# A change to a kernel

A Trainium2 kernel in Tile for eight cores. Each change is traced through the code before it is run; then its result is given, and at the end why.

## The inputs

From the reference program:

~~~python
kernel_name = 'mk_sandwich_d1_jaxref_r2_dba93c'
_drawn_inputs = setup_float32
def setup_float32(seed: int=0):
    np.random.seed(seed)
    _w = jnp.asarray
    def _L0_attn_setup():
        import math
        import jax, jax.numpy as jnp
        import numpy as np
        B, S, D, H = (2, 1024, 512, 16)
        HD = D // H
        key = jax.random.key(0)
        k1, k2, k3 = jax.random.split(key, 3)
        h = jax.random.normal(k1, (B, S, D), dtype=jnp.float32)
        Wqvk = jax.random.normal(k2, (D, 3 * D), dtype=jnp.float32) * (1.0 / math.sqrt(D))
        Wo = jax.random.normal(k3, (D, D), dtype=jnp.float32) * (1.0 / math.sqrt(D))
        return {'h': h, 'Wqvk': Wqvk, 'Wo': Wo}
    _L0_attn_in = _L0_attn_setup()
    def _L0_ffn_setup():
        import jax, jax.numpy as jnp
        import numpy as np
        B, S, D_MODEL, D_FF = (4, 1024, 512, 2048)
        def _quantum_transform(hidden, theta, w_real, w_imag):
            imag = w_imag * jnp.sin(theta + hidden * 0.1)
            quantum_phase = jnp.cos(theta) * w_real + jnp.sin(theta) * w_imag
            return hidden + quantum_phase * imag * 0.1
        key = jax.random.key(0)
        ks = jax.random.split(key, 8)
        return {'x': jax.random.normal(ks[0], (B, S, D_MODEL), dtype=jnp.float32), 'W1': jax.random.normal(ks[1], (D_MODEL, D_FF), dtype=jnp.float32) * (1.0 / np.sqrt(D_MODEL)), 'b1': jnp.zeros((D_FF,), dtype=jnp.float32), 'quantum_phases': jax.random.normal(ks[2], (D_FF,), dtype=jnp.float32) * (2.0 * np.pi), 'quantum_weights_real': jax.random.normal(ks[3], (D_FF,), dtype=jnp.float32) * 0.1, 'quantum_weights_imag': jax.random.normal(ks[4], (D_FF,), dtype=jnp.float32) * 0.1, 'W2': jax.random.normal(ks[5], (D_FF, D_MODEL), dtype=jnp.float32) * (1.0 / np.sqrt(D_FF)), 'b2': jnp.zeros((D_MODEL,), dtype=jnp.float32)}
    _L0_ffn_in = _L0_ffn_setup()
    _d = {'L0_attn_h': _L0_attn_in['h'], 'L0_attn_Wqvk': _L0_attn_in['Wqvk'], 'L0_attn_Wo': _L0_attn_in['Wo'], 'L0_ffn_W1': _L0_ffn_in['W1'], 'L0_ffn_b1': _L0_ffn_in['b1'], 'L0_ffn_quantum_phases': _L0_ffn_in['quantum_phases'], 'L0_ffn_quantum_weights_real': _L0_ffn_in['quantum_weights_real'], 'L0_ffn_quantum_weights_imag': _L0_ffn_in['quantum_weights_imag'], 'L0_ffn_W2': _L0_ffn_in['W2'], 'L0_ffn_b2': _L0_ffn_in['b2']}
    _x0 = _d['L0_attn_h']
    _d['L0_attn_h'] = jax.random.normal(jax.random.fold_in(jax.random.key(0), 1), (8, 1024, 512), dtype=_x0.dtype)
    del _x0
    return _d
def setup_float32(seed=0):
    import zlib
    import numpy as np
    out = dict(_drawn_inputs(seed))
    spreads = {'L0_ffn_b1': (0.0, 0.1), 'L0_ffn_b2': (0.0, 0.1)}
    factors = {'L0_ffn_quantum_phases': 8.0,
     'L0_ffn_quantum_weights_real': 39.4,
     'L0_ffn_quantum_weights_imag': 8.0}
    for name, (base, spread) in spreads.items():
        noise = np.random.default_rng([zlib.crc32(name.encode()), seed]).standard_normal(out[name].shape)
        drawn = base * np.exp(spread * noise) if base else spread * noise
        out[name] = jnp.asarray(drawn.astype(out[name].dtype))
    for name, factor in factors.items():
        out[name] = (out[name] * factor).astype(out[name].dtype)
    return out
def setup_inputs():
    return {k: jnp.asarray(v).astype(jnp.bfloat16) for k, v in setup_float32(0).items()}
~~~

## The kernel

This version passes the check below.

~~~python
import math
import concourse.bass as bass
import concourse.tile as tile
from concourse import mybir
from concourse.kernels.custom_comms.operand import get_peer_info
from concourse.libnrt import PhysicalAddress, logical_to_physical_core_id
BF = mybir.dt.bfloat16
F32 = mybir.dt.float32
F16 = mybir.dt.float16
ACT = mybir.ActivationFunctionType
ALU = mybir.AluOpType
S, D, H, HD, FF = 1024, 512, 16, 32, 2048
NT = S // 128
NK = D // 128
NF = FF // 128
EPS = 1e-5
SCALE = 1.0 / math.sqrt(D)
TWO_PI = 6.283185
I32, I16 = mybir.dt.int32, mybir.dt.int16
TURN = 65536.0
LIMIT = 60.0
def input_shard_spec():
    return {"L0_attn_h": (("core_a", "core_b", "hbm"), None, None)}
def kernel(tc, ins, outs):
    nc = tc.nc
    out = outs[0]
    x_d = ins["L0_attn_h"]
    with (
        tc.sbuf_pool(name="const", bufs=1) as cp,
        tc.sbuf_pool(name="act", bufs=1) as ap,
        tc.sbuf_pool(name="work", bufs=2) as wp,
        tc.sbuf_pool(name="small", bufs=6) as sp,
        tc.psum_pool(name="ps", bufs=1) as pp,
    ):
        E = mybir.EngineType
        x = ap.tile([128, NT, D], BF, name="x")
        xv = x_d[0].rearrange("(t p) d -> p t d", p=128)
        wq, wv, wk = (cp.tile([128, NK, D], BF, name=n) for n in ("wq", "wv", "wk"))
        wqv = ins["L0_attn_Wqvk"].rearrange("(k p) n -> p k n", p=128)
        wo = cp.tile([128, NK, D], BF, name="wo")
        w1 = cp.tile([128, NK, FF], BF, name="w1")
        w2 = cp.tile([128, NF, D], BF, name="w2")
        vecs = cp.tile([64, 128], BF, name="vecs")
        b2 = cp.tile([128, D], BF, name="b2")
        for t in range(4):
            (nc.sync, nc.scalar)[t % 2].dma_start(out=x[:, t, :], in_=xv[:, t, :])
        nc.sync.dma_start(out=wv[:], in_=wqv[:, :, D : 2 * D])
        nc.scalar.dma_start(out=wk[:], in_=wqv[:, :, 2 * D :])
        nc.sync.dma_start(out=wq[:], in_=wqv[:, :, 0:D])
        nc.sync.dma_start(out=x[:, 4:8, :], in_=xv[:, 4:8, :])
        for i, n in enumerate(
            ("L0_ffn_quantum_phases", "L0_ffn_quantum_weights_real", "L0_ffn_quantum_weights_imag", "L0_ffn_b1")
        ):
            nc.sync.dma_start(out=vecs[16 * i : 16 * i + 16, :], in_=ins[n].rearrange("(t p) -> t p", p=128))
        nc.sync.dma_start(out=wo[:], in_=ins["L0_attn_Wo"].rearrange("(k p) n -> p k n", p=128))
        nc.sync.dma_start(out=w1[:], in_=ins["L0_ffn_W1"].rearrange("(k p) n -> p k n", p=128))
        nc.sync.dma_start(out=w2[:], in_=ins["L0_ffn_W2"].rearrange("(k p) n -> p k n", p=128))
        nc.sync.dma_start(out=b2[:], in_=ins["L0_ffn_b2"][:].partition_broadcast(128))
        ident = cp.tile([128, 128], BF, name="ident")
        nc.vector.memset(ident[:], 1.0)
        nc.gpsimd.affine_select(
            out=ident[:], in_=ident[:], pattern=[[-1, 128]], compare_op=ALU.is_equal, fill=0.0, base=0, channel_multiplier=1
        )
        epst = cp.tile([128, 1], F32, name="epst")
        nc.vector.memset(epst[:], EPS)
        mhalf = cp.tile([128, 1], F32, name="mhalf")
        nc.vector.memset(mhalf[:], -0.5)
        v = ap.tile([128, NT, H, HD + 1], BF, name="v")
        nc.gpsimd.memset(v[:, :, :, HD : HD + 1], 1.0)
        rest = ap.tile([128, 4, D], BF, name="rest")
        nc.gpsimd.memset(rest[:], 0.0)
        o = ap.tile([128, NT, D], BF, name="o")
        warm = o[:, 0, :]
        nc.vector.memset(warm, 1.0)
        def mm_tile(dt=F32):
            t = pp.tile([128, 512], dt, name="mm", tag="mm", bufs=2)
            return t
        def low_half(i32):
            return i32.bitcast(I16).rearrange("p (n two) -> p n two", two=2)[:, :, 0]
        vt = cp.tile([128, 64], F32, name="vt")
        turns = cp.tile([128, 2, 16], F32, name="turns")
        amp = cp.tile([128, 16], F32, name="amp")
        ph, wr, wi, b1 = (vt[:, 16 * i : 16 * i + 16] for i in range(4))
        def consts():
            vt_ps = mm_tile(BF)
            nc.tensor.transpose(vt_ps[:, :64], vecs[:], ident[:64, :64])
            nc.vector.tensor_copy(vt[:], vt_ps[:, :64])
            for c in range(2):
                nc.vector.tensor_scalar(turns[:, c, :], ph, TURN / (2 * math.pi), c * TURN / 4, ALU.mult, ALU.add)
        def amplitudes():
            sc_i = cp.tile([128, 2, 16], I32, name="sc_i")
            nc.vector.tensor_copy(sc_i[:], turns[:])
            sc = cp.tile([128, 2, 16], F32, name="sc")
            sin = nc.scalar.activation(
                sc[:],
                low_half(sc_i[:].rearrange("p a b -> p (a b)")).rearrange("p (a b) -> p a b", a=2),
                ACT.Sin,
                scale=TWO_PI / TURN,
            )
            chain("sin", sin)
            tmp = cp.tile([128, 16], F32, name="tmp")
            nc.vector.tensor_mul(amp[:], sc[:, 1, :], wr)
            nc.vector.tensor_mul(tmp[:], sc[:, 0, :], wi)
            nc.vector.tensor_add(amp[:], amp[:], tmp[:])
            nc.vector.tensor_mul(amp[:], amp[:], wi)
            nc.vector.tensor_scalar(amp[:], amp[:], 0.1, None, ALU.mult)
        fill = []
        def add(cost, fn, label=None):
            fill.append((cost, fn, label))
        def capture(fn):
            at = len(fill)
            fn()
            items = fill[at:]
            del fill[at:]
            return items
        credit = [0.0]
        def run(budget):
            credit[0] += budget
            while fill and credit[0] > 0.5 * fill[0][0]:
                cost, fn, _ = fill.pop(0)
                fn()
                credit[0] -= cost
            if not fill:
                credit[0] = 0.0
        def need(label):
            while any(l == label for _, _, l in fill):
                fill.pop(0)[1]()
        def moments(src):
            st = sp.tile([128, 6], F32, name="st")
            nc.vector.bn_stats(st[:], src)
            mv = sp.tile([128, 2], F32, name="mv")
            nc.vector.bn_aggr(mv[:], st[:])
            return mv
        def stats(src):
            mv = moments(src)
            rs = sp.tile([128, 1], F32, name="rs")
            ve = sp.tile([128, 1], F32, name="ve")
            nc.gpsimd.tensor_scalar(ve[:], mv[:, 1:2], EPS, None, ALU.add)
            nc.gpsimd.tensor_tensor(rs[:], ve[:], mhalf[:], ALU.pow)
            return mv, rs
        def stats_sqrt(src):
            mv = moments(src)
            rs = sp.tile([128, 1], F32, name="rs")
            chain("sqrt", nc.scalar.activation(rs[:], mv[:, 1:2], ACT.Sqrt, bias=epst[:]))
            nc.vector.reciprocal(rs[:], rs[:])
            return mv, rs
        def normed(src, mv, rs, name, on_act=False):
            xn = wp.tile([128, D], BF, name=name, tag=name, bufs=2 if name == "yn" else 4)
            if on_act:
                nm = sp.tile([128, 1], F32, name="nm")
                nc.gpsimd.tensor_scalar(nm[:], mv[:, 0:1], rs[:], -1.0, ALU.mult, ALU.mult)
                nc.scalar.activation(xn[:], src, ACT.Identity, bias=nm[:], scale=rs[:])
            else:
                nc.vector.tensor_scalar(xn[:], src, mv[:, 0:1], rs[:], ALU.subtract, ALU.mult)
            return xn
        def transp(src, dst, on_act=False):
            ps = mm_tile(BF)
            for k in range(NK):
                nc.tensor.transpose(ps[:, k * 128 : k * 128 + 128], src[:, k * 128 : k * 128 + 128], ident[:])
            (nc.scalar.copy if on_act else nc.vector.tensor_copy)(dst, ps[:].rearrange("p (k n) -> p k n", k=NK))
        def matmuls(pairs, evac, label=None):
            def group():
                ps = mm_tile()
                for n, (lhsT, rhs) in enumerate(pairs):
                    nc.tensor.matmul(
                        ps[:], lhsT() if callable(lhsT) else lhsT, rhs, start=n == 0, stop=n == len(pairs) - 1
                    )
                evac(ps)
            add(265 * len(pairs), group, label)
        xnT = [ap.tile([128, NK, 512], BF, name=f"xnT{g}", tag=f"xnT{g}", bufs=1) for g in range(2)]
        qT = ap.tile([128, 4, S], BF, name="qT", tag="wide0", bufs=1)
        kT = ap.tile([128, 4, S], BF, name="kT", tag="wide1", bufs=1)
        def ln1(g):
            out = []
            for t in range(4):
                src = x[:, g * 4 + t, :]
                xn = normed(src, *(stats if g else stats_sqrt)(src), "xa")
                out.append(lambda xn=xn, t=t: transp(xn, xnT[g][:, :, t * 128 : t * 128 + 128], g == 0))
            return out
        top = cp.tile([128, 2, 4, 2], F32, name="top")
        def proj_qk(g, hg):
            c = hg * 128
            def evac(ps, n, dst):
                row = dst[:, hg, g * 512 : g * 512 + 512]
                (nc.scalar.copy if g == 0 and hg == 0 else nc.vector.tensor_copy)(row, ps[:])
                nc.vector.tensor_reduce(
                    out=top[:, n, hg, g : g + 1], in_=row, axis=mybir.AxisListType.X, op=ALU.max, apply_absolute_value=True
                )
            for n, (w, dst) in enumerate(((wk, kT), (wq, qT))):
                matmuls(
                    [(w[:, k, c : c + 128], xnT[g][:, k, :]) for k in range(NK)],
                    lambda ps, n=n, dst=dst: evac(ps, n, dst),
                    f"qk{g}{hg}",
                )
        def proj_v(g, t):
            matmuls(
                [(xnT[g][:, k, t * 128 : t * 128 + 128], wv[:, k, :]) for k in range(NK)],
                lambda ps: nc.scalar.copy(v[:, g * 4 + t, :, 0:HD], ps[:].rearrange("p (h e) -> p h e", h=H)),
                f"v{g}",
            )
        prev = {}
        def chain(kind, inst):
            if prev.get("kind", kind) != kind:
                prev["wall"] = prev["last"]
            if "wall" in prev:
                tc.add_manual_dep(
                    inst.ins,
                    prev["wall"].ins.name,
                    mybir.DependencyInfo(mybir.DependencyClass.NoSync, mybir.DependencyReason.DATA),
                    reason="few table switches",
                )
            prev["kind"], prev["last"] = kind, inst
        def scores(unit):
            n = len(unit)
            pt = wp.tile([128, 4, 512], BF, name="pt", tag="pt", bufs=6)
            pss = [pp.tile([128, 2, 512], F32, name="scp", tag="scp", bufs=3) for _ in range(2)]
            for c, (i, hg, tb) in enumerate(unit):
                for j in range(4):
                    nc.tensor.matmul(
                        pss[j // 2][:, j % 2, c * 128 : c * 128 + 128],
                        kT[32 * j : 32 * j + 32, hg, tb * 128 : tb * 128 + 128],
                        qT[32 * j : 32 * j + 32, hg, i * 128 : i * 128 + 128],
                        start=True,
                        stop=True,
                    )
            for half in range(2):
                ex = nc.scalar.activation(
                    pt[:, 2 * half : 2 * half + 2, : n * 128], pss[half][:, :, : n * 128], ACT.Exp, scale=SCALE
                )
                chain("exp", ex)
            for c, (i, hg, tb) in enumerate(unit):
                if i == tb:
                    dg = pt[:, :, c * 128 : c * 128 + 128]
                    nc.gpsimd.affine_select(
                        out=dg, in_=dg, pattern=[[0, 4], [1, 128]], compare_op=ALU.is_ge, fill=0.0, base=0, channel_multiplier=-1
                    )
            return pt
        def attn_out(part, where):
            po = mm_tile()
            m = len(part)
            for n, (i, hg) in enumerate(part):
                for j in range(4):
                    for tb in range(i + 1):
                        pt, c = where[i, hg, tb]
                        nc.tensor.matmul(
                            po[:, n * 132 + j * 33 : n * 132 + j * 33 + 33],
                            pt[:, j, c * 128 : c * 128 + 128],
                            v[:, tb, hg * 4 + j, :],
                            start=tb == 0,
                            stop=tb == i,
                        )
            pv = po[:, : m * 132].rearrange("p (n h e) -> p n h e", n=m, h=4)
            rc = sp.tile([128, m, 4], F32, name="rc", tag=f"rc{m}")
            nc.vector.reciprocal(rc[:], pv[:, :, :, HD])
            i, hg = part[0]
            if m == 1 or part[1][1] == hg:
                dst = o[:, i : i + m, hg * 128 : hg * 128 + 128].rearrange("p n (h e) -> p n h e", h=4)
            else:
                dst = o[:, i, hg * 128 : (hg + m) * 128].rearrange("p (n h e) -> p n h e", n=m, h=4)
            nc.vector.tensor_mul(dst, pv[:, :, :, 0:HD], rc[:].unsqueeze(3).broadcast_to([128, m, 4, HD]))
        def attention(triples, before, budget, after):
            where = {}
            late = []
            pts = []
            count = {}
            for u in range(0, len(triples) + 8, 4):
                unit = triples[u : u + 4]
                if unit:
                    for tr in unit:
                        before(*tr)
                    pts.append(scores(unit))
                    for c, tr in enumerate(unit):
                        where[tr] = (pts[-1], c)
                    late.append([(i, hg) for i, hg, tb in unit if i == tb])
                if u >= 8:
                    done = late.pop(0)
                    while done:
                        m = 1
                        if len(done) > 1 and (done[1][0] == done[0][0]) != (done[1][1] == done[0][1]):
                            m = 2
                        part, done = done[:m], done[m:]
                        need(f"v{part[-1][0] // 4}")
                        attn_out(part, where)
                        for i, _ in part:
                            count[i] = count.get(i, 0) + 1
                            if count[i] == 4:
                                after(i, pts[u // 4 - 1 :])
                run(budget(unit))
        def range_check():
            best = cp.tile([128, 2, 4], F32, name="best")
            nc.vector.tensor_tensor(best[:], top[:, :, :, 0], top[:, :, :, 1], ALU.max)
            prod = cp.tile([128, 4], F32, name="prod")
            nc.vector.tensor_mul(prod[:], best[:, 0, :], best[:, 1, :])
            nc.vector.tensor_scalar(prod[:], prod[:], 1e30, None, ALU.min)
            pm = cp.tile([128, 4, 4], BF, name="pm")
            for j in range(4):
                nc.vector.tensor_scalar(pm[:, j, :], prod[:], heads[:, j : j + 1], None, ALU.mult)
            box.append(pm)
        box = []
        def range_flag():
            pm = box[0]
            ps = mm_tile()
            nc.tensor.matmul(ps[0:1, :16], v[:, 0, 0, HD : HD + 1], pm[:].rearrange("p a b -> p (a b)"), start=True, stop=True)
            big = cp.tile([1, 1], F32, name="big")
            nc.vector.reduce_max(out=big[:], in_=ps[0:1, :16], axis=mybir.AxisListType.X)
            flag = cp.tile([1, 1], I32, name="flag")
            nc.vector.tensor_scalar(flag[:], big[:], LIMIT / SCALE, None, ALU.is_gt)
            regs.append(nc.values_load(flag[:], min_val=0, max_val=1))
        regs = []
        future = cp.tile([128, 15 * 128], BF, name="future")
        heads = cp.tile([128, 4], F32, name="heads")
        def masks():
            nc.gpsimd.memset(heads[:], 1.0)
            nc.gpsimd.affine_select(
                out=heads[:], in_=heads[:], pattern=[[-32, 4]], compare_op=ALU.is_ge, fill=0.0, base=0, channel_multiplier=1
            )
            nc.gpsimd.affine_select(
                out=heads[:], in_=heads[:], pattern=[[32, 4]], compare_op=ALU.is_ge, fill=0.0, base=31, channel_multiplier=-1
            )
        slow = cp.tile([128, 3, S], BF, name="slow")
        slow_q = cp.tile([128, 128], BF, name="slow_q")
        def exact():
            nc.gpsimd.memset(future[:], -3e38)
            nc.gpsimd.affine_select(
                out=future[:],
                in_=future[:],
                pattern=[[1, 15 * 128]],
                compare_op=ALU.is_gt,
                fill=0.0,
                base=-896,
                channel_multiplier=-1,
            )
            sc = pp.tile([128, 2, 512], F32, name="scp", tag="scp", bufs=3)
            po = mm_tile()
            flat = sc[:].rearrange("p a b -> p (a b)")
            p, pT, ks = slow[:, 0, :], slow[:, 1, :], slow[:, 2, :]
            pw = po[:].bitcast(BF)
            with tc.For_i(0, NT) as i, tc.For_i(0, 4) as hg:
                nc.vector.tensor_copy(
                    slow_q[:], qT[:, bass.ds(hg, 1), bass.ds(i * 128, 128)].rearrange("p a b -> p (a b)")
                )
                nc.vector.tensor_copy(ks, kT[:, bass.ds(hg, 1), :].rearrange("p a b -> p (a b)"))
                for j in range(4):
                    rows = slice(32 * j, 32 * j + 32)
                    for g in range(2):
                        nc.tensor.matmul(
                            sc[:, g, :], slow_q[rows, :], ks[rows, g * 512 : g * 512 + 512], start=True, stop=False
                        )
                        nc.tensor.matmul(
                            sc[:, g, :], ident[:], future[:, bass.ds(i * -128 + 896 + g * 512, 512)], start=False, stop=True
                        )
                    mx = sp.tile([128, 1], F32, name="mx", tag="mx", bufs=1)
                    nc.vector.reduce_max(out=mx[:], in_=flat, axis=mybir.AxisListType.X)
                    nc.vector.tensor_scalar(mx[:], mx[:], -SCALE, None, ALU.mult)
                    nc.scalar.activation(p, flat, ACT.Exp, bias=mx[:], scale=SCALE)
                    for tb in range(NT):
                        nc.tensor.transpose(pw[:, tb * 128 : tb * 128 + 128], p[:, tb * 128 : tb * 128 + 128], ident[:])
                    nc.vector.tensor_copy(pT, pw)
                    for tb in range(NT):
                        vv = v[:, tb, bass.ds(hg * 4 + j, 1), :].rearrange("p a b -> p (a b)")
                        nc.tensor.matmul(
                            po[:, : HD + 1], pT[:, tb * 128 : tb * 128 + 128], vv, start=tb == 0, stop=tb == NT - 1
                        )
                    rc = sp.tile([128, 1], F32, name="rcs", tag="rcs", bufs=1)
                    nc.vector.reciprocal(rc[:], po[:, HD : HD + 1])
                    nc.vector.tensor_scalar(
                        o[:, bass.ds(i, 1), bass.ds(hg * 128 + j * 32, 32)].rearrange("p a b -> p (a b)"),
                        po[:, :HD],
                        rc[:],
                        None,
                        ALU.mult,
                    )
            nc.vector.tensor_copy(rest[:], o[:, 4:8, :])
            nc.vector.memset(qT[:], 0.0)
            nc.vector.memset(v[:, :, :, 0:HD], 0.0)
        def guard(live):
            with tc.If(regs[0] != 0, preferred_fallthrough_block=False):
                exact()
                for pt in live:
                    nc.vector.memset(pt[:], 1.0)
        x1 = mine = x
        x1nT = [ap.tile([128, NK, 512], BF, name=f"x1nT{g}", tag=f"xnT{1 + g}", bufs=1) for g in range(2)]
        def post_attn(i):
            box = []
            def tr():
                box.append(wp.tile([128, NK, 128], BF, name="oT"))
                transp(o[:, i, :], box[0][:], i == 7)
            def fin(ps):
                y = wp.tile([128, D], BF, name="y")
                (nc.scalar.copy if i == 7 else nc.vector.tensor_copy)(y[:], ps[:])
                fill.insert(min(len(fill), 1), (0, lambda: norm(y), None))
            def norm(y):
                yn = normed(y[:], *stats(y[:]), "yn")
                (nc.vector if i == 7 else nc.gpsimd).tensor_add(x1[:, i, :], yn[:], x[:, i, :])
                box.append(normed(x1[:, i, :], *stats(x1[:, i, :]), "xn"))
            mms = [(lambda k=k: box[0][:, k, :], wo[:, k, :]) for k in range(NK)]
            return (
                [(280, tr, None)],
                capture(lambda: matmuls(mms, fin)),
                [(280, lambda: transp(box[1], x1nT[i // 4][:, :, (i % 4) * 128 : (i % 4) * 128 + 128], i >= 4), None)],
            )
        wide = [
            [ap.tile([128, 8, 512], BF, name=f"hb{g}_{c}", tag=f"wide{c + 2 - 2 * g}", bufs=1) for c in range(2)]
            for g in range(2)
        ]
        hb = [[wide[g][f // 8][:, f % 8, :] for f in range(NF)] for g in range(2)]
        rr = [[ap.tile([128, 512], I32, name=f"rr{f}", tag=f"rr{f % 8}", bufs=2) for f in range(NF)] for g in range(2)]
        def ffn1(g, f):
            def evac(ps):
                if f < 12 if g == 0 else f % 4 == 3:
                    nc.vector.tensor_scalar(hb[g][f], ps[:], b1[:, f : f + 1], None, ALU.add)
                else:
                    nc.scalar.activation(hb[g][f], ps[:], ACT.Identity, bias=b1[:, f : f + 1])
                nc.gpsimd.tensor_scalar(
                    rr[g][f][:], hb[g][f], 0.1 * TURN / (2 * math.pi), turns[:, 0, f : f + 1], ALU.mult, ALU.add
                )
            matmuls([(w1[:, k, f * 128 : f * 128 + 128], x1nT[g][:, k, :]) for k in range(NK)], evac, f"ffn1{g}{f // 8}")
        def ffn_act(g, f):
            s = wp.tile([128, 512], BF, name="s", tag="s", bufs=3)
            sin = nc.scalar.activation(s[:], low_half(rr[g][f][:]), ACT.Sin, scale=TWO_PI / TURN)
            chain("sin", sin)
            nc.vector.tensor_scalar(s[:], s[:], amp[:, f : f + 1], None, ALU.mult)
            nc.vector.tensor_add(hb[g][f], s[:], hb[g][f])
            nc.vector.tensor_scalar(hb[g][f], hb[g][f], 0.0, None, ALU.max)
        acc = {}
        def ffn2(i, f0, f1):
            g, t = divmod(i, 4)
            if f0 == 0:
                acc[i] = mm_tile() if i == 3 else pp.tile([128, 512], F32, name="acc", tag="scp", bufs=3)
            ps = acc[i][:]
            for f in range(f0, f1):
                nc.tensor.matmul(
                    ps, hb[g][f][:, t * 128 : t * 128 + 128], w2[:, f, :], start=f == 0, stop=f == NF - 1
                )
            if f1 == NF:
                y = wp.tile([128, D], BF, name="y")
                nc.vector.tensor_add(y[:], ps, b2[:])
                yn = normed(y[:], *(stats_sqrt if i >= 4 else stats)(y[:]), "yn")
                nc.vector.tensor_add(mine[:, i, :], yn[:], x1[:, i, :])
                gather(i)
        every = [nc.dram_tensor(f"every{i}", [8, 128, D], BF) for i in range(NT)]
        ov = out.rearrange("b (t p) d -> p b t d", p=128)
        def gather(i):
            for arm in tc.SwitchCoreId([E.Pool, E.SP], n=512):
                rank = arm.logical % 8
                base = arm.logical - rank
                def pa_of(r):
                    return PhysicalAddress.from_phys(logical_to_physical_core_id(base + r, arm.node_id_4), node_id=arm.node_id_4)
                root = pa_of(0)
                if rank == 0:
                    if i == 0:
                        cc.wait_entry_barrier(synchronizes=[])
                    nc.sync.dma_start(out=ov[:, 0, i, :], in_=mine[:, i, :])
                    inc = sum(get_peer_info(pa_of(r), root).peer_dma_mask.bit_count() for r in range(1, 8))
                    cc.wait_inc(cc.sems[i], inc, acquire=[every[i][:]])
                    nc.sync.dma_start(
                        out=out[1:8, i * 128 : i * 128 + 128, :].rearrange("b t d -> b (t d)"),
                        in_=every[i][1:8].rearrange("b t d -> b (t d)"),
                    )
                else:
                    info = get_peer_info(arm.pa, root)
                    cc.remote_dma(
                        every[i][rank],
                        mine[:, i, :],
                        remote_sem=cc.sems[i],
                        pid=root.pnc,
                        routing_id=root.rid,
                        dma_engine_mask=info.peer_dma_mask,
                    )
        with (
            tc.collective(replica_groups=[list(range(8))], shared_outs=[e[:] for e in every], sems=NT) as cc,
            tc.manual_schedule(engines={E.PE}),
        ):
            ps = mm_tile()
            for _ in range(9):
                nc.tensor.matmul(ps[:], warm[:, :128], warm, start=True, stop=True)
            turn = ln1(0)
            turn[0]()
            for t in range(4):
                if t < 3:
                    turn[t + 1]()
                proj_v(0, t)
                run(1e9)
            proj_qk(0, 0)
            run(1e9)
            junk = sp.tile([128, 1], F32, name="junk", tag="mx", bufs=1)
            chain("exp", nc.scalar.activation(junk[:], epst[:], ACT.Exp))
            turn = ln1(1)
            with tc.block(schedule_with_timeline_sim=True):
                masks()
                proj_qk(0, 1)
                for fn in turn:
                    add(280, fn)
                proj_qk(0, 2)
                proj_qk(0, 3)
                add(60, consts)
                for hg in range(4):
                    proj_qk(1, hg)
                for t in range(4):
                    if t == 2:
                        add(20, range_check, "v1")
                    proj_v(1, t)
                add(20, range_flag, "v1")
                norms = {}
                def before(i, hg, tb):
                    need(f"qk{i // 4}{hg}")
                def after(i, live):
                    if i == 3:
                        need("v1")
                        guard(live)
                        post = [post_attn(n) for n in range(4)]
                        fill.extend(post[0][0])
                        for n in range(4):
                            if n < 3:
                                fill.extend(post[n + 1][0])
                            fill.extend(post[n][1])
                            add(300, lambda: None)
                        for n in range(4):
                            add(700, lambda: None)
                            fill.extend(post[n][2])
                        for f in range(NF):
                            ffn1(0, f)
                    elif i > 3:
                        nc.vector.tensor_add(o[:, i, :], o[:, i, :], rest[:, i - 4, :])
                        tr, mm, norms[i] = post_attn(i)
                        fill[2:2] = tr
                        fill[4:4] = mm
                triples = [(i, hg, tb) for hg in range(4) for i in range(4) for tb in range(i + 1)]
                triples += [(i, hg, tb) for i in range(4, NT) for hg in range(4) for tb in range(i + 1)]
                attention(triples, before, lambda unit: 1500 if unit and unit[0][0] < 4 else 950, after)
                run(1e9)
                amplitudes()
                for f in range(NF):
                    ffn_act(0, f)
            for f in range(0, NF, 4):
                for i in range(4):
                    ffn2(i, f, f + 4)
                    if f == 8 and i < 3:
                        norms[4 + i][0][1]()
                    if f == 12 and i == 0:
                        norms[7][0][1]()
            for f in range(NF):
                ffn1(1, f)
            run(1e9)
            for f in range(NF):
                ffn_act(1, f)
            for i in range(4, 8):
                ffn2(i, 0, NF)
~~~

## The check

Each version is built for the chip and then run in the instruction-level simulator with its race detector on. The run must end, and the outputs must be finite and agree with the reference within bounds. A version can fail by a data race, a semaphore race, a deadlock, NaN or inf, wrong values, a read of memory that it has not written, or a refusal by the build. The simulator fills memory that was never written with NaN and refuses most reads of bytes that still belong to an earlier tile. Tile gives a tile its slot at its first write; tiles of one tag take their slots in the order in which the code first writes them, while other ready work may be reordered; a deadlock over slots is found when the kernel is built.

## Change 1, to the kernel above

~~~diff
--- before.py
+++ after.py
@@ -19,6 +19,7 @@
 I32, I16 = mybir.dt.int32, mybir.dt.int16
 TURN = 65536.0
 LIMIT = 60.0
+NORM_DELAY = 3000
 def input_shard_spec():
     return {"L0_attn_h": (("core_a", "core_b", "hbm"), None, None)}
 def kernel(tc, ins, outs):
@@ -67,8 +68,7 @@
         nc.vector.memset(mhalf[:], -0.5)
         v = ap.tile([128, NT, H, HD + 1], BF, name="v")
         nc.gpsimd.memset(v[:, :, :, HD : HD + 1], 1.0)
-        rest = ap.tile([128, 4, D], BF, name="rest")
-        nc.gpsimd.memset(rest[:], 0.0)
+        x1 = mine = ap.tile([128, NT, D], BF, name="x1")
         o = ap.tile([128, NT, D], BF, name="o")
         warm = o[:, 0, :]
         nc.vector.memset(warm, 1.0)
@@ -107,12 +107,6 @@
         fill = []
         def add(cost, fn, label=None):
             fill.append((cost, fn, label))
-        def capture(fn):
-            at = len(fill)
-            fn()
-            items = fill[at:]
-            del fill[at:]
-            return items
         credit = [0.0]
         def run(budget):
             credit[0] += budget
@@ -123,8 +117,18 @@
             if not fill:
                 credit[0] = 0.0
         def need(label):
-            while any(l == label for _, _, l in fill):
-                fill.pop(0)[1]()
+            for item in [f for f in fill if f[2] == label]:
+                fill.remove(item)
+                item[1]()
+        def put(delay, cost, fn):
+            at = 0
+            while at < len(fill) and delay > 0:
+                delay -= fill[at][0]
+                at += 1
+            if delay > 0:
+                fill.insert(at, (delay, lambda: None, None))
+                at += 1
+            fill.insert(at, (cost, fn, None))
         def moments(src):
             st = sp.tile([128, 6], F32, name="st")
             nc.vector.bn_stats(st[:], src)
@@ -177,19 +181,14 @@
                 xn = normed(src, *(stats if g else stats_sqrt)(src), "xa")
                 out.append(lambda xn=xn, t=t: transp(xn, xnT[g][:, :, t * 128 : t * 128 + 128], g == 0))
             return out
-        top = cp.tile([128, 2, 4, 2], F32, name="top")
         def proj_qk(g, hg):
             c = hg * 128
-            def evac(ps, n, dst):
-                row = dst[:, hg, g * 512 : g * 512 + 512]
-                (nc.scalar.copy if g == 0 and hg == 0 else nc.vector.tensor_copy)(row, ps[:])
-                nc.vector.tensor_reduce(
-                    out=top[:, n, hg, g : g + 1], in_=row, axis=mybir.AxisListType.X, op=ALU.max, apply_absolute_value=True
-                )
-            for n, (w, dst) in enumerate(((wk, kT), (wq, qT))):
+            for w, dst in ((wk, kT), (wq, qT)):
                 matmuls(
                     [(w[:, k, c : c + 128], xnT[g][:, k, :]) for k in range(NK)],
-                    lambda ps, n=n, dst=dst: evac(ps, n, dst),
+                    lambda ps, dst=dst: (nc.scalar.copy if g == 0 and hg == 0 else nc.vector.tensor_copy)(
+                        dst[:, hg, g * 512 : g * 512 + 512], ps[:]
+                    ),
                     f"qk{g}{hg}",
                 )
         def proj_v(g, t):
@@ -235,6 +234,7 @@
                         out=dg, in_=dg, pattern=[[0, 4], [1, 128]], compare_op=ALU.is_ge, fill=0.0, base=0, channel_multiplier=-1
                     )
             return pt
+        rcs = cp.tile([128, NT, H], F32, name="rcs")
         def attn_out(part, where):
             po = mm_tile()
             m = len(part)
@@ -250,27 +250,29 @@
                             stop=tb == i,
                         )
             pv = po[:, : m * 132].rearrange("p (n h e) -> p n h e", n=m, h=4)
-            rc = sp.tile([128, m, 4], F32, name="rc", tag=f"rc{m}")
-            nc.vector.reciprocal(rc[:], pv[:, :, :, HD])
             i, hg = part[0]
+            if m == 1 or part[1][1] == hg:
+                rc = rcs[:, i : i + m, hg * 4 : hg * 4 + 4]
+            else:
+                rc = rcs[:, i, hg * 4 : (hg + m) * 4].rearrange("p (n h) -> p n h", n=m)
+            nc.vector.reciprocal(rc, pv[:, :, :, HD])
             if m == 1 or part[1][1] == hg:
                 dst = o[:, i : i + m, hg * 128 : hg * 128 + 128].rearrange("p n (h e) -> p n h e", h=4)
             else:
                 dst = o[:, i, hg * 128 : (hg + m) * 128].rearrange("p (n h e) -> p n h e", n=m, h=4)
-            nc.vector.tensor_mul(dst, pv[:, :, :, 0:HD], rc[:].unsqueeze(3).broadcast_to([128, m, 4, HD]))
+            nc.vector.tensor_mul(dst, pv[:, :, :, 0:HD], rc.unsqueeze(3).broadcast_to([128, m, 4, HD]))
         def attention(triples, before, budget, after):
             where = {}
             late = []
-            pts = []
             count = {}
             for u in range(0, len(triples) + 8, 4):
                 unit = triples[u : u + 4]
                 if unit:
                     for tr in unit:
                         before(*tr)
-                    pts.append(scores(unit))
+                    pt = scores(unit)
                     for c, tr in enumerate(unit):
-                        where[tr] = (pts[-1], c)
+                        where[tr] = (pt, c)
                     late.append([(i, hg) for i, hg, tb in unit if i == tb])
                 if u >= 8:
                     done = late.pop(0)
@@ -284,46 +286,32 @@
                         for i, _ in part:
                             count[i] = count.get(i, 0) + 1
                             if count[i] == 4:
-                                after(i, pts[u // 4 - 1 :])
+                                after(i)
                 run(budget(unit))
+        ok = cp.tile([128, 2, NT * H], BF, name="ok")
         def range_check():
-            best = cp.tile([128, 2, 4], F32, name="best")
-            nc.vector.tensor_tensor(best[:], top[:, :, :, 0], top[:, :, :, 1], ALU.max)
-            prod = cp.tile([128, 4], F32, name="prod")
-            nc.vector.tensor_mul(prod[:], best[:, 0, :], best[:, 1, :])
-            nc.vector.tensor_scalar(prod[:], prod[:], 1e30, None, ALU.min)
-            pm = cp.tile([128, 4, 4], BF, name="pm")
-            for j in range(4):
-                nc.vector.tensor_scalar(pm[:, j, :], prod[:], heads[:, j : j + 1], None, ALU.mult)
-            box.append(pm)
-        box = []
+            flat = rcs[:].rearrange("p a b -> p (a b)")
+            nc.vector.tensor_scalar(ok[:, 0, :], flat, math.exp(-LIMIT), None, ALU.is_ge)
+            nc.vector.tensor_scalar(ok[:, 1, :], flat, math.exp(LIMIT), None, ALU.is_le)
+            nc.vector.tensor_tensor(ok[:, 0, :], ok[:, 0, :], ok[:, 1, :], ALU.mult)
         def range_flag():
-            pm = box[0]
             ps = mm_tile()
-            nc.tensor.matmul(ps[0:1, :16], v[:, 0, 0, HD : HD + 1], pm[:].rearrange("p a b -> p (a b)"), start=True, stop=True)
-            big = cp.tile([1, 1], F32, name="big")
-            nc.vector.reduce_max(out=big[:], in_=ps[0:1, :16], axis=mybir.AxisListType.X)
+            nc.tensor.matmul(ps[0:1, :128], v[:, 0, 0, HD : HD + 1], ok[:, 0, :], start=True, stop=True)
+            least = cp.tile([1, 1], F32, name="least")
+            nc.vector.tensor_reduce(out=least[:], in_=ps[0:1, :128], axis=mybir.AxisListType.X, op=ALU.min)
             flag = cp.tile([1, 1], I32, name="flag")
-            nc.vector.tensor_scalar(flag[:], big[:], LIMIT / SCALE, None, ALU.is_gt)
-            regs.append(nc.values_load(flag[:], min_val=0, max_val=1))
-        regs = []
-        future = cp.tile([128, 15 * 128], BF, name="future")
-        heads = cp.tile([128, 4], F32, name="heads")
-        def masks():
-            nc.gpsimd.memset(heads[:], 1.0)
+            nc.vector.tensor_scalar(flag[:], least[:], 127.5, None, ALU.is_lt)
+            return flag
+        def exact():
+            work = [wp.tile([128, 4, 512], BF, name="pt", tag="pt", bufs=6) for _ in range(2)]
+            p, pT = (work[0][:, 2 * n : 2 * n + 2, :].rearrange("p a b -> p (a b)") for n in range(2))
+            future = work[1][:].rearrange("p a b -> p (a b)")[:, : 15 * 128]
+            slow_q = work[1][:].rearrange("p a b -> p (a b)")[:, 15 * 128 :]
+            ks = slow_k[:]
+            nc.gpsimd.memset(future, -3e38)
             nc.gpsimd.affine_select(
-                out=heads[:], in_=heads[:], pattern=[[-32, 4]], compare_op=ALU.is_ge, fill=0.0, base=0, channel_multiplier=1
-            )
-            nc.gpsimd.affine_select(
-                out=heads[:], in_=heads[:], pattern=[[32, 4]], compare_op=ALU.is_ge, fill=0.0, base=31, channel_multiplier=-1
-            )
-        slow = cp.tile([128, 3, S], BF, name="slow")
-        slow_q = cp.tile([128, 128], BF, name="slow_q")
-        def exact():
-            nc.gpsimd.memset(future[:], -3e38)
-            nc.gpsimd.affine_select(
-                out=future[:],
-                in_=future[:],
+                out=future,
+                in_=future,
                 pattern=[[1, 15 * 128]],
                 compare_op=ALU.is_gt,
                 fill=0.0,
@@ -333,11 +321,10 @@
             sc = pp.tile([128, 2, 512], F32, name="scp", tag="scp", bufs=3)
             po = mm_tile()
             flat = sc[:].rearrange("p a b -> p (a b)")
-            p, pT, ks = slow[:, 0, :], slow[:, 1, :], slow[:, 2, :]
             pw = po[:].bitcast(BF)
             with tc.For_i(0, NT) as i, tc.For_i(0, 4) as hg:
                 nc.vector.tensor_copy(
-                    slow_q[:], qT[:, bass.ds(hg, 1), bass.ds(i * 128, 128)].rearrange("p a b -> p (a b)")
+                    slow_q, qT[:, bass.ds(hg, 1), bass.ds(i * 128, 128)].rearrange("p a b -> p (a b)")
                 )
                 nc.vector.tensor_copy(ks, kT[:, bass.ds(hg, 1), :].rearrange("p a b -> p (a b)"))
                 for j in range(4):
@@ -361,7 +348,7 @@
                         nc.tensor.matmul(
                             po[:, : HD + 1], pT[:, tb * 128 : tb * 128 + 128], vv, start=tb == 0, stop=tb == NT - 1
                         )
-                    rc = sp.tile([128, 1], F32, name="rcs", tag="rcs", bufs=1)
+                    rc = sp.tile([128, 1], F32, name="rce", tag="rce", bufs=1)
                     nc.vector.reciprocal(rc[:], po[:, HD : HD + 1])
                     nc.vector.tensor_scalar(
                         o[:, bass.ds(i, 1), bass.ds(hg * 128 + j * 32, 32)].rearrange("p a b -> p (a b)"),
@@ -370,41 +357,88 @@
                         None,
                         ALU.mult,
                     )
-            nc.vector.tensor_copy(rest[:], o[:, 4:8, :])
-            nc.vector.memset(qT[:], 0.0)
-            nc.vector.memset(v[:, :, :, 0:HD], 0.0)
-        def guard(live):
-            with tc.If(regs[0] != 0, preferred_fallthrough_block=False):
+            turned = sc[:, 0, :].bitcast(BF)[:, :512]
+            oT, y, yn = p[:, :512], p[:, 512:], pT[:, :512]
+            quarters = "p (k n) -> p k n"
+            def flip(src, dst):
+                for k in range(NK):
+                    nc.tensor.transpose(turned[:, k * 128 : k * 128 + 128], src[:, k * 128 : k * 128 + 128], ident[:])
+                nc.vector.tensor_copy(dst, turned.rearrange(quarters, k=NK))
+            for g in range(2):
+                with tc.For_i(0, 4) as t:
+                    row = lambda a, at: a[:, bass.ds(at, 1), :].rearrange("p a b -> p (a b)")
+                    flip(row(o, t + 4 * g), oT.rearrange(quarters, k=NK))
+                    for k in range(NK):
+                        nc.tensor.matmul(
+                            sc[:, 1, :], oT[:, k * 128 : k * 128 + 128], wo[:, k, :], start=k == 0, stop=k == NK - 1
+                        )
+                    nc.vector.tensor_copy(y, sc[:, 1, :])
+                    mv, rs = stats(y)
+                    nc.vector.tensor_scalar(yn, y, mv[:, 0:1], rs[:], ALU.subtract, ALU.mult)
+                    nc.vector.tensor_add(row(x1, t + 4 * g), yn, row(x, t + 4 * g))
+                    nc.vector.tensor_copy(y, row(x1, t + 4 * g))
+                    mv, rs = stats(y)
+                    nc.vector.tensor_scalar(yn, y, mv[:, 0:1], rs[:], ALU.subtract, ALU.mult)
+                    nc.vector.tensor_copy(row(xn, t), yn)
+                    if g == 0:
+                        flip(yn, x1nT[0][:, :, bass.ds(t * 128, 128)])
+            for c in range(2):
+                with tc.For_i(0, 8) as f:
+                    for k in range(NK):
+                        nc.tensor.matmul(
+                            sc[:, 1, :],
+                            w1[:, k, bass.ds(f * 128 + c * 1024, 128)],
+                            x1nT[0][:, k, :],
+                            start=k == 0,
+                            stop=k == NK - 1,
+                        )
+                    ff = bass.ds(f + 8 * c, 1)
+                    dst = wide[0][c][:, bass.ds(f, 1), :].rearrange("p a b -> p (a b)")
+                    nc.vector.tensor_scalar(dst, sc[:, 1, :], b1[:, ff], None, ALU.add)
+                    nc.vector.tensor_scalar(
+                        rr[:, ff, :].rearrange("p a b -> p (a b)"),
+                        dst,
+                        0.1 * TURN / (2 * math.pi),
+                        turns[:, 0, ff],
+                        ALU.mult,
+                        ALU.add,
+                    )
+        slow_k = cp.tile([128, S], BF, name="slow_k")
+        def guard(flag):
+            reg = nc.values_load(flag[:], min_val=0, max_val=1)
+            with tc.If(reg != 0, preferred_fallthrough_block=False):
                 exact()
-                for pt in live:
-                    nc.vector.memset(pt[:], 1.0)
-        x1 = mine = x
-        x1nT = [ap.tile([128, NK, 512], BF, name=f"x1nT{g}", tag=f"xnT{1 + g}", bufs=1) for g in range(2)]
+        x1nT = [ap.tile([128, NK, 512], BF, name=f"x1nT{g}", tag=f"xnT{2 - g}", bufs=1) for g in range(2)]
+        xn = cp.tile([128, 4, D], BF, name="xn")
+        def turn2(i):
+            transp(xn[:, i % 4, :], x1nT[i // 4][:, :, (i % 4) * 128 : (i % 4) * 128 + 128], i >= 4)
+            if i == 3:
+                for f in range(NF):
+                    ffn1(0, f)
         def post_attn(i):
-            box = []
+            oT = wp.tile([128, NK, 128], BF, name="oT")
             def tr():
-                box.append(wp.tile([128, NK, 128], BF, name="oT"))
-                transp(o[:, i, :], box[0][:], i == 7)
-            def fin(ps):
+                transp(o[:, i, :], oT[:], i == 7)
+            def mm():
+                ps = mm_tile()
+                for k in range(NK):
+                    nc.tensor.matmul(ps[:], oT[:, k, :], wo[:, k, :], start=k == 0, stop=k == NK - 1)
                 y = wp.tile([128, D], BF, name="y")
                 (nc.scalar.copy if i == 7 else nc.vector.tensor_copy)(y[:], ps[:])
-                fill.insert(min(len(fill), 1), (0, lambda: norm(y), None))
-            def norm(y):
                 yn = normed(y[:], *stats(y[:]), "yn")
                 (nc.vector if i == 7 else nc.gpsimd).tensor_add(x1[:, i, :], yn[:], x[:, i, :])
-                box.append(normed(x1[:, i, :], *stats(x1[:, i, :]), "xn"))
-            mms = [(lambda k=k: box[0][:, k, :], wo[:, k, :]) for k in range(NK)]
-            return (
-                [(280, tr, None)],
-                capture(lambda: matmuls(mms, fin)),
-                [(280, lambda: transp(box[1], x1nT[i // 4][:, :, (i % 4) * 128 : (i % 4) * 128 + 128], i >= 4), None)],
-            )
+                mv, rs = stats(x1[:, i, :])
+                nc.vector.tensor_scalar(xn[:, i % 4, :], x1[:, i, :], mv[:, 0:1], rs[:], ALU.subtract, ALU.mult)
+                if i < 4:
+                    put(NORM_DELAY, 280, lambda: turn2(i))
+            put(300, 280, tr)
+            put(1400, 1060, mm)
         wide = [
             [ap.tile([128, 8, 512], BF, name=f"hb{g}_{c}", tag=f"wide{c + 2 - 2 * g}", bufs=1) for c in range(2)]
             for g in range(2)
         ]
         hb = [[wide[g][f // 8][:, f % 8, :] for f in range(NF)] for g in range(2)]
-        rr = [[ap.tile([128, 512], I32, name=f"rr{f}", tag=f"rr{f % 8}", bufs=2) for f in range(NF)] for g in range(2)]
+        rr = ap.tile([128, NF, 512], I32, name="rr")
         def ffn1(g, f):
             def evac(ps):
                 if f < 12 if g == 0 else f % 4 == 3:
@@ -412,12 +446,12 @@
                 else:
                     nc.scalar.activation(hb[g][f], ps[:], ACT.Identity, bias=b1[:, f : f + 1])
                 nc.gpsimd.tensor_scalar(
-                    rr[g][f][:], hb[g][f], 0.1 * TURN / (2 * math.pi), turns[:, 0, f : f + 1], ALU.mult, ALU.add
+                    rr[:, f, :], hb[g][f], 0.1 * TURN / (2 * math.pi), turns[:, 0, f : f + 1], ALU.mult, ALU.add
                 )
             matmuls([(w1[:, k, f * 128 : f * 128 + 128], x1nT[g][:, k, :]) for k in range(NK)], evac, f"ffn1{g}{f // 8}")
         def ffn_act(g, f):
             s = wp.tile([128, 512], BF, name="s", tag="s", bufs=3)
-            sin = nc.scalar.activation(s[:], low_half(rr[g][f][:]), ACT.Sin, scale=TWO_PI / TURN)
+            sin = nc.scalar.activation(s[:], low_half(rr[:, f, :]), ACT.Sin, scale=TWO_PI / TURN)
             chain("sin", sin)
             nc.vector.tensor_scalar(s[:], s[:], amp[:, f : f + 1], None, ALU.mult)
             nc.vector.tensor_add(hb[g][f], s[:], hb[g][f])
@@ -487,7 +521,6 @@
             chain("exp", nc.scalar.activation(junk[:], epst[:], ACT.Exp))
             turn = ln1(1)
             with tc.block(schedule_with_timeline_sim=True):
-                masks()
                 proj_qk(0, 1)
                 for fn in turn:
                     add(280, fn)
@@ -497,37 +530,20 @@
                 for hg in range(4):
                     proj_qk(1, hg)
                 for t in range(4):
-                    if t == 2:
-                        add(20, range_check, "v1")
                     proj_v(1, t)
-                add(20, range_flag, "v1")
-                norms = {}
                 def before(i, hg, tb):
                     need(f"qk{i // 4}{hg}")
-                def after(i, live):
-                    if i == 3:
-                        need("v1")
-                        guard(live)
-                        post = [post_attn(n) for n in range(4)]
-                        fill.extend(post[0][0])
-                        for n in range(4):
-                            if n < 3:
-                                fill.extend(post[n + 1][0])
-                            fill.extend(post[n][1])
-                            add(300, lambda: None)
-                        for n in range(4):
-                            add(700, lambda: None)
-                            fill.extend(post[n][2])
-                        for f in range(NF):
-                            ffn1(0, f)
-                    elif i > 3:
-                        nc.vector.tensor_add(o[:, i, :], o[:, i, :], rest[:, i - 4, :])
-                        tr, mm, norms[i] = post_attn(i)
-                        fill[2:2] = tr
-                        fill[4:4] = mm
-                triples = [(i, hg, tb) for hg in range(4) for i in range(4) for tb in range(i + 1)]
+                triples = [(i, hg, tb) for p in (0, 2) for hg in range(4) for i in (p, p + 1) for tb in range(i + 1)]
                 triples += [(i, hg, tb) for i in range(4, NT) for hg in range(4) for tb in range(i + 1)]
-                attention(triples, before, lambda unit: 1500 if unit and unit[0][0] < 4 else 950, after)
+                attention(triples, before, lambda unit: 1500 if unit and unit[0][0] < 4 else 950, post_attn)
+                range_check()
+                run(1500)
+                flag = range_flag()
+                later = fill[-2:]
+                del fill[-2:]
+                run(1e9)
+                guard(flag)
+                fill.extend(later)
                 run(1e9)
                 amplitudes()
                 for f in range(NF):
@@ -536,9 +552,9 @@
                 for i in range(4):
                     ffn2(i, f, f + 4)
                     if f == 8 and i < 3:
-                        norms[4 + i][0][1]()
+                        turn2(4 + i)
                     if f == 12 and i == 0:
-                        norms[7][0][1]()
+                        turn2(7)
             for f in range(NF):
                 ffn1(1, f)
             run(1e9)
~~~

### Trace

1. Hunks in order.
- `NORM_DELAY = 3000` is added.
- `rest` goes; `x1 = mine` becomes its own `[128, 8, 512]` tile.
- `capture` goes; `need` now removes only items carrying its label; `put` inserts an item after a given cost.
- `top` and its reduction leave `proj_qk`.
- `attn_out` writes reciprocals into `rcs`; `attention` calls `after(i)`.
- `range_check` and `range_flag` use `rcs` and `ok`.
- `exact` works in two `pt` tiles plus `slow_k`, and recomputes x1, xn, x1nT[0], hb[0] and rr.
- x1nT tags swap to `xnT{2 - g}`; `xn` is one tile of four rows.
- `post_attn` allocates `oT`, then queues `tr` and `mm` through `put`.
- `rr` is one tile. The triple order changes. The guard moves behind attention, with two queue items held back.

2. Selective `need`: can qk1 run before the `xnT[1]` transposes? Step 0 holds triples (0,0,0),(1,0,0),(1,0,1),(0,1,0), so `need("qk01")` removes those two items. `run(1500)` then pops the four 280-cost transposes, leaving credit 380. They precede every qk1 and v1 item, so that is closed by the loop in `run`.

3. `rcs` coverage: `range_check` reads all 8×16 columns. It follows `attention`, where each (i, hg) passes `attn_out` once (144 triples, last at u=148), so all 128 columns have a writer. With layer-normed inputs the sums lie far inside e^±60. Each column of `ok` then sums to 128, and `flag` is 0.

4. `range_flag`: `v[:, 0, 0, HD:HD+1]` is [128,1] and `ok[:, 0, :]` is [128,128], both bf16 in SBUF; the output is 128 fp32 columns of one bank. VectorE reduces it from PSUM, its single tensor input. Legal by the engine table of the Trainium skill's PSUM page.

5. x1nT tags: x1nT1 shares `xnT1` with xnT[1], whose readers qk1/v1 are issued before the `turn2(4 + i)` calls. x1nT0 has tag xnT2 alone. Nothing wrong there.

6. `put` and the order of `tr` against `mm`. `put(300, 280, tr)` comes first, then `put(1400, 1060, mm)`. Each walks `fill` until its delay is used up and inserts at that index. Question: can one item swallow both 300 and 1400? Then both compute the same index, and the later insertion, `mm`, lands ahead of `tr`. A 1060 item alone cannot; 299+1060 = 1359 is still below 1400. A dummy placed by `fill.insert(at, (delay, lambda: None, None))` can be as large as NORM_DELAY. So the queue has to be run by hand, with K = 1060.

7. Start: [qk01×2, T×4, qk02×2, qk03×2, C60, qk10..qk13 (8 K), v1×4], credit 0.
- Step 0: ends with credit 380.
- Step 1: `need` takes qk02; 1880 pays for qk03 twice; −240.
- Step 2: 1260; C, one qk10; 140.
- Step 3: 1640; qk10, qk11; −480.
- Step 4: unit 2 finishes i=0 and i=1. tr0 and mm0, then tr1 and mm1 give [K, tr1, tr0, mm1, K, mm0, K, K, K, v×4]. `mm` is behind its own `tr` both times. Credit 1020 pays K; −40.
- Step 5: 1460; tr1, tr0, mm1, which puts turn2(1) three items deep; −160.
- Step 6: 1340; qk12; 280.
- Step 7: 1780; mm0, qk12; −340.
- Step 8: 1160; turn2(1), qk13; −180.
- Step 9: 1320; qk13, turn2(0); −20. Left: v×4.

8. From step 10 the budget is 950, since `unit[0][0]` is 4.
- Step 10: unit 8 completes i=2: [v, tr2, v, mm2, v, v]. 930 pays v; −130.
- Step 11: unit 9 completes i=3. In [tr2, v, mm2, v, v], tr3 goes to index 2 (280+1060), then mm3 to index 3: [tr2, v, tr3, mm3, mm2, v, v]. 820 pays tr2, then v (540 > 530); −520.
- Step 12: no finish. 430 pays tr3; 150.
- Step 13: (4,0) finishes; `need("v1")` removes the last two v. Fill is [mm3, mm2]. 1100 pays mm3, whose `put(NORM_DELAY, ...)` finds only mm2: 3000−1060 leaves a dummy of 1940. Fill [mm2, D1940, t3], credit 40.
- Step 14: 990 pays mm2, which appends D780 and t2: [D1940, t3, D780, t2], credit −70.
- Step 15: credit 880; D1940 needs more than 970, so it stays.

9. Step 16 handles unit 14, indices 56–59, all (4,3,1..4), so count[4] reaches 4 and `post_attn(4)` is called with D1940 at the head. `put(300, 280, tr)`: 300−1940 < 0, at=1, giving [D1940, tr4, t3, ...]. `put(1400, 1060, mm)`: 1400−1940 < 0, at=1 again, giving [D1940, mm4, tr4, t3, D780, t2]. Then 1830 pays the dummy; −110. Step 17: 840 > 530, so mm4 is called before tr4.

10. Consequence. mm4 issues `nc.tensor.matmul(ps[:], oT[:, k, :], wo[:, k, :], ...)`. The only writer of that `oT` is the copy inside `tr`, `transp(o[:, i, :], oT[:], i == 7)`, which comes later in the program. `oT` was made at `oT = wp.tile([128, NK, 128], BF, name="oT")`, with no write between. PE follows `tc.manual_schedule(engines={E.PE})`, and dependencies follow program order, so nothing moves the copy ahead of the four matmuls. They read a tile with no content; its slot is given only at a first write.

11. Could an arithmetic slip rescue this? The inversion needs D1940 at the head at step 16. At step 15 the credit is 90 short of the threshold. The schedule is pure Python, so it is the same on every build.

12. Other places, briefly. turn2(3) stands ahead of turn2(2), but ffn1(0,·) is appended at the end, behind t2, so x1nT[0] is complete first. `exact` adds register-held offsets in stationary operands (`w1[:, k, bass.ds(...)]`) and pointer scalars (`b1[:, ff]`); the Trainium skill does not say whether the builder takes them, so that remains open. `later = fill[-2:]` affects only emission order in the untaken case.

13. Weighing. The certain fault is mm4 reading `oT` for row tile 4 before any write: uninitialised bytes, or bytes of an earlier `oT`. It is met while the kernel is traced or run, before any output is compared. Should the builder treat the slotless read as an unplaceable tile, it could surface as a refusal or a slot deadlock, which ranks lower. The forecast is a read of unwritten memory.

Verdict before the run: it reads memory that it has not written, or goes out of bounds (chance of passing: 4 in 100).

### Result

The version read memory that it had not written, or went out of bounds.

~~~text
concourse.bass_interp.WorkerFailure: Worker process crashed during simulation: 1 (exit code 1), 2 (exit code 1), 3 (exit code 1), 4 (exit code 1), 5 (exit code 1), 6 (exit code 1), 7 (exit code 1), 8 (exit code 1)
Worker 1 raised RuntimeError: Attempt to read data for sbuf tensor oT_1275 (id: 137) accessed memory that's potentially conflicting with
- oT_989 (line 419, id: 111)
(The other workers' errors are in this exception's `raised`, and on stderr.)
~~~

## Trying a fix

Steps 9 and 10 found it: `mm4` reads unwritten oT_1275, whose bytes are still oT_989's. Queueing `mm` before `tr` keeps every pair ordered, even at one index. The same separation at `later`, a recount shows, holds `mm7` behind the guard with a stale `oT`; one item suffices.

~~~diff
--- before.py
+++ after.py
@@ -432,6 +432,6 @@
                 if i < 4:
                     put(NORM_DELAY, 280, lambda: turn2(i))
+            put(1400, 1060, mm)
             put(300, 280, tr)
-            put(1400, 1060, mm)
         wide = [
             [ap.tile([128, 8, 512], BF, name=f"hb{g}_{c}", tag=f"wide{c + 2 - 2 * g}", bufs=1) for c in range(2)]
@@ -540,6 +540,6 @@
                 run(1500)
                 flag = range_flag()
-                later = fill[-2:]
-                del fill[-2:]
+                later = fill[-1:]
+                del fill[-1:]
                 run(1e9)
                 guard(flag)
~~~

The shorter walk cannot pass `mm`, so `tr` lands ahead of it. Recounted, step 17 runs tr4 then mm4; each turn2(i) precedes mm(4+i), and at most two `oT` tiles are live. The queue ends [mm7, ffn1(0,15)], so only the latter is held. The previous version built, so space is unchanged; a later fault in the one-tile `xn`, `rr` or `exact` may still be hidden. Chance of passing: 82 in 100.

The patched version passed the check.

The run confirms that the unwritten read is gone; no chip run was made. Swapping the insertions cures the fault and leaves the change standing. Directly behind a long dummy, `tr` and `mm` become adjacent, so work between them is lost. The `later` hunk was not tested alone, and if the flag is 0, as step 3 expects, the taken branch that it protects did not run; it gives up one held item. `later` still picks by position, where the label `ffn101` would be safer.

## Why change 1 failed

When `put` inserts the writer first and then the reader with the longer delay, the reader stays behind only if no item can use up both delays. When the reader is inserted first, the writer's shorter walk stops at or before it, so the writer always lands ahead. Both follow from the arithmetic of `put`. Before the change, `fill[2:2] = tr` and `fill[4:4] = mm` fixed the order by position, and `box[0]` did not exist until `tr` ran.

The second fault, found by recount and shown by no run, has this rule: a matmul behind the guard must not read a copy of `o` made before it, because `exact` may rewrite `o` in between. In the failing version the two held items are `mm7` and the last `ffn1(0, ...)`. With the branch taken, `mm7` would overwrite the recomputed row tile 7 from the old `oT`.

On hardware the first fault would probably give wrong values: no earlier write of this `oT` exists for the read to wait for, so row tile 4 would probably be computed from another tile's activations.

The trace in hindsight. Steps 9 and 10 decided the case and hold; step 6 had named the route by which one item swallows both delays. Step 8's credits recount as printed, up to the 880 that leaves D1940 at the head.

The result settles step 13's doubt: the builder did not refuse the early read. It also settles that the operands left open in step 12 build, though not that the taken branch computes correctly. Step 3's "far inside e^±60" was a guess about the data that no run printed a value for.

Step 12's remark on `later` speaks of the untaken case alone. The queue was not run to its end there, so the trace missed that one of the two held items is `mm7`, whose `oT` is stale in the taken case.

To carry over. When a producer and its consumer are put into a cost-ordered queue by two independent insertions, look at which is inserted first. If it is the producer, run the queue with its largest padding item at the head and check that one item cannot satisfy both delays; inserting the consumer first, with the longer delay, removes that case. Then run the queue to the end, and check that no cut by position parts the pair.
